# Spiking feed-forward layer with residual over two token sequences

A Trainium2 kernel in raw Bass, and a series of changes to it. Each change is traced through the code, then its result is given.

Five engine queues run side by side, ordered by hand-written semaphore waits. SP loads `x` pieces into `x_sb[b]` and weight pairs into `w_sb`; ACT, with DVE for the first 128 columns of chunk 0, turns the first-layer weights into `table_hidden`, and PE multiplies them chunk by chunk with `w2_sb` into `ps_table`. DVE totals the positive part of `x` per block, PE accumulates the totals in `ps_turn`, and DVE compares them with thresholds to find the tokens that spike. The row for a token without spikes is summed partly by DVE in `idle_part` (`BY_HAND` chunks) and partly by PE in four 32-partition strips of `ps_idle`; DVE and Pool then add it to `x_sb` piece by piece, and SP stores each piece once its `idle_added[b][q]` rises. Pool scatters the spike rows after `idle_stored[b]` is full, and a branch taken when `redo > 1` handles the remaining cases.

## The inputs

The reference program's inputs, by name, type and shape:

~~~text
x: float32 [2, 2048, 512]
cond_1024: float32 [2, 512]
L0_ffn_w1: float32 [512, 2048]
L0_ffn_b1: float32 [2048]
L0_ffn_w2: float32 [2048, 512]
L0_ffn_b2: float32 [512]
~~~

## The kernel

This version passes the check below. Parts that the changes do not touch are left out, as marked.

~~~python
from contextlib import ExitStack
import numpy as np
import concourse.bass as bass
from concourse import mybir
ALU = mybir.AluOpType
ACT = mybir.ActivationFunctionType
AXIS = mybir.AxisListType
F32 = mybir.dt.float32
BF16 = mybir.dt.bfloat16
I32 = mybir.dt.int32
P = 128
DT = 0.001
PER_DT = float(np.float32(1.0 / float(np.float32(DT))))
def spike_ffn(nc, x, x_turned, cond, cond_cols, w1, w_pairs, b1_cols, b2, out):
    B, S, D = x.shape
    F = w1.shape[1]
    BLK = S // P
    DC = D // P
    FC = F // P
    NE = B * DC
    ROWS = B * S
    XQ = 4
    TQ = BLK // XQ
    XH = 8
    TH = BLK // XH
    WQ = 4
    STRIP = 32
    STRIPS = P // STRIP
    BY_HAND = 5
    WARM = 8
    FAR = 4.0 * ROWS
    NOT_FIRST = 1024.0
    assert BLK == 16 and D == 512 and B == 2 and F == 2048
    x_blk = x.rearrange("b (p t) d -> b p t d", t=BLK)
    out_blk = out.rearrange("b (p t) d -> b p t d", t=BLK)
    out_rows = out.rearrange("b s d -> (b s) d")
    x_rows = x.rearrange("b s d -> (b s) d")
    x_sixteen = x_turned.rearrange("b d (k t) -> (b d k) t", t=BLK)
    def piece(q):
        return slice(q * TQ, (q + 1) * TQ)
    with ExitStack() as ctx:
        def sb(name, shape, dt=F32):
            return ctx.enter_context(nc.sbuf_tensor(name, shape, dt))
        def sem(name):
            return ctx.enter_context(nc.semaphore(name))
        def psum(name):
            return ctx.enter_context(nc.psum_tensor(name, [P, 512], F32))
        x_sb = [sb(f"x_sb{b}", [P, BLK, D]) for b in range(B)]
        w_sb = sb("w_sb", [P, FC, 2, D])
        w1_sb = sb("w1_sb", [P, DC, F])
        total_two = [sb(f"total_two{b}", [P, TH, D]) for b in range(B)]
        total = [sb(f"total{b}", [P, D]) for b in range(B)]
        block_sum = sb("block_sum", [P, B, DC, P + 1])
        under = [sb(f"under{b}", [P, DC, P]) for b in range(B)]
        idle_part = sb("idle_part", [P, D])
        idle_base = sb("idle_base", [P, D])
        idle_row = sb("idle_row", [P, D])
        b2_row = sb("b2_row", [P, D])
        weigh = sb("weigh", [P, 7 * P], BF16)
        same = sb("same", [P, D], BF16)
        hot = sb("hot", [P, NE, P])
        spk_t = sb("spk_t", [P, DC, P])
        ident = sb("ident", [P, P])
        upper = sb("upper", [P, P])
        up_to = sb("up_to", [P, P])
        ones = sb("ones", [P, P])
        token_keep = sb("token_keep", [P, DC * BLK], BF16)
        b1_col = sb("b1_col", [P, FC])
        relu_b1 = sb("relu_b1", [P, FC])
        minus_relu_b1 = sb("minus_relu_b1", [P, FC])
        start_c = sb("start_c", [P, NE])
        goal = sb("goal", [P, 2, NE])
        half_ulp = sb("half_ulp", [P, 2, NE])
        start_t = sb("start_t", [P, 2, NE])
        below = sb("below", [P, 2, NE])
        theta_p = sb("theta_p", [P, 2, NE])
        theta_q = sb("theta_q", [P, 2, NE])
        theta_c = sb("theta_c", [P, 2, NE])
        theta = sb("theta", [P, 2, NE])
        theta_sum = sb("theta_sum", [P, 2, NE])
        part_i = sb("part_i", [P, 1], I32)
        strip_i = sb("strip_i", [P, 1], I32)
        strip_first = sb("strip_first", [P, 1])
        slot_i = sb("slot_i", [P, P], I32)
        slot_name = sb("slot_name", [P, P])
        sixteen_i = sb("sixteen_i", [P, NE], I32)
        sixteen_f = sb("sixteen_f", [P, NE])
        blocks_under = sb("blocks_under", [P, NE])
        sum_at = sb("sum_at", [P, NE])
        sixteen_at = sb("sixteen_at", [P, NE], I32)
        some = sb("some", [P, NE])
        valid = sb("valid", [P, NE])
# ... lines 93 to 105 left out
        not_single = sb("not_single", [P, NE])
        to_single = sb("to_single", [P, NE], I32)
        none_far = sb("none_far", [P, 1])
        from_general = sb("from_general", [P, 1], I32)
        general_x = sb("general_x", [P, D])
        to_general = sb("to_general", [P, 1], I32)
        over_two = sb("over_two", [P, NE])
        under_zero = sb("under_zero", [P, NE])
# ... lines 114 to 118 left out
        redo_f = sb("redo_f", [P, 1])
        redo_i = sb("redo_i", [P, 1], I32)
        table_hidden = w_sb[:, :, 0, :]
        w2_sb = w_sb[:, :, 1, :]
        hidden = [w_sb[:, m // 4, 0, m % 4 * P:(m % 4 + 1) * P] for m in range(FC)]
        table_row = [w_sb[:, 4 + c, 0, :] for c in range(DC)]
        new_row = w_sb[:, 8, 0, :]
# ... lines 126 to 133 left out
        own_floor = again[:, 8, :]
        own_near = again[:, 9, :].bitcast(I32)
        own_spk = again[:, 10, :]
        own_row = again[:, 11, :]
        own_rate = again[:, 12, :]
        own_at = sb("own_at", [P, 1])
        own_at_i = sb("own_at_i", [P, 1], I32)
        own_token = sb("own_token", [P, 1])
        is_last = sb("is_last", [P, 1])
# ... lines 143 to 151 left out
        ps_checks = ps_table[DC - 1]
        x_in = [[sem(f"x_in{b}_{h}") for h in range(XH)] for b in range(B)]
        w_in = [sem(f"w_in{m}") for m in range(FC)]
        w2_first_in = sem("w2_first_in")
        w1_in = [sem(f"w1_in{i}") for i in range(WQ)]
        start_in = sem("start_in")
        b1_in = sem("b1_in")
        b2_in = sem("b2_in")
        const_ready = sem("const_ready")
        ones_ready = sem("ones_ready")
        pool_step = sem("pool_step")
        dve_step = sem("dve_step")
        act_step = sem("act_step")
        scaled_ready = sem("scaled_ready")
        b1_ready = sem("b1_ready")
        relu_b1_ready = sem("relu_b1_ready")
        first_columns_ready = sem("first_columns_ready")
        table_hidden_ready = sem("table_hidden_ready")
        table_summed = sem("table_summed")
        table_rows_ready = sem("table_rows_ready")
        totals_ready = sem("totals_ready")
        totals_summed = sem("totals_summed")
        blocks_compared = sem("blocks_compared")
        sums_ready = sem("sums_ready")
        idle_part_cleared = sem("idle_part_cleared")
        b2_first_in = sem("b2_first_in")
        idle_part_ready = sem("idle_part_ready")
        sixteen_listed = sem("sixteen_listed")
        sixteen_got = [sem(f"sixteen_got{b}") for b in range(B)]
        token_ready = sem("token_ready")
        token_spread = sem("token_spread")
        met_counted = sem("met_counted")
        leads_ready = sem("leads_ready")
        leads_before = sem("leads_before")
        slot_ready = sem("slot_ready")
        hot_ready = sem("hot_ready")
        slots_found = sem("slots_found")
        singles_listed = sem("singles_listed")
        general_listed = sem("general_listed")
        general_got = sem("general_got")
        odd_ready = sem("odd_ready")
        checks_summed = sem("checks_summed")
        redo_ready = sem("redo_ready")
        strip_first_ready = sem("strip_first_ready")
        strips_summed = sem("strips_summed")
        strips_copied = sem("strips_copied")
        idle_summed = sem("idle_summed")
        idle_copied = sem("idle_copied")
        reading_psum = sem("reading_psum")
        idle_added = [[sem(f"idle_added{b}_{q}") for q in range(XQ)] for b in range(B)]
        idle_stored = [sem(f"idle_stored{b}") for b in range(B)]
        spk_ready = sem("spk_ready")
        hidden_summed = sem("hidden_summed")
        hidden_ready = sem("hidden_ready")
        out_summed = sem("out_summed")
        row_ready = sem("row_ready")
# ... lines 208 to 223 left out
        def over(ap, n):
            return ap.rearrange("p (t o) -> p t o", o=1).to_broadcast([P, ap.shape[1], n])
        def along(ap, m):
            return ap.rearrange("p (o k) -> p o k", o=1).to_broadcast([P, m, ap.shape[1]])
        def own(b):
            return slice(b * DC, (b + 1) * DC)
        def redo_count(eng):
            return eng.value_load(redo_i[0:1, 0:1], min_val=1, max_val=BLK + 1)
        block = ctx.enter_context(nc.Block())
        @block.sync
        def _(sp):
            def load_pair(m):
                sp.dma_start(w_sb[:, m, :, :], w_pairs[m * P:(m + 1) * P, :, :]).then_inc(w_in[m], 16)
            def load_x(h):
                b, half = h // XH, h % XH
                tokens = slice(half * TH, (half + 1) * TH)
                sp.dma_start(x_sb[b][:, tokens, :], x_blk[b, :, tokens, :]).then_inc(x_in[b][half], 16)
            sp.dma_start(w_sb[:, 0, 0, :], w_pairs[0:P, 0, :]).then_inc(w_in[0], 16)
            sp.dma_start(w_sb[:, 0, 1, :], w_pairs[0:P, 1, :]).then_inc(w2_first_in, 16)
            load_pair(1)
            sp.dma_start(start_c[:, :], cond_cols).then_inc(start_in, 16)
            load_x(0)
            load_pair(2)
            load_x(1)
            for m in range(3, 8):
                load_pair(m)
                load_x(2 * m - 4)
                if m < 7:
                    load_x(2 * m - 3)
            load_pair(8)
            load_x(11)
            load_x(12)
            load_pair(9)
            for h in range(13, B * XH):
                load_x(h)
            for m in range(10, FC):
                load_pair(m)
            sp.dma_start(b2_row[:, :], b2.rearrange("(o d) -> o d", o=1).to_broadcast([P, D])).then_inc(b2_in, 16)
            for i in range(WQ):
                part = slice(i * (F // WQ), (i + 1) * (F // WQ))
                sp.dma_start(w1_sb[:, :, part], w1.rearrange("(c p) f -> p c f", p=P)[:, :, part]).then_inc(w1_in[i], 16)
            def store_idle(b, q):
                sp.wait_ge(idle_added[b][q], 1)
                sp.dma_start(out_blk[b, :, piece(q), :], x_sb[b][:, piece(q), :]).then_inc(idle_stored[b], 16)
            for b, q in ((0, 0), (0, 2), (0, 3), (0, 1), (1, 3), (1, 0), (1, 1), (1, 2)):
                store_idle(b, q)
            for b in range(B):
                sp.wait_ge(idle_stored[b], 16 * XQ)
            sp.wait_ge(singles_scattered, 16 * NE)
            sp.wait_ge(general_scattered, 16)
        @block.gpsimd
        def _(pool):
            steps = [0]
            def chain(ins):
                steps[0] += 1
                ins.then_inc(pool_step, 1)
                pool.wait_ge(pool_step, steps[0])
            chain(pool.memset(ones[:, :], 1.0))
            pool.sem_inc(ones_ready, 1)
            chain(pool.memset(ident[:, :], 0.0))
            chain(pool.memset(weigh[:, :], NOT_FIRST))
            pool.iota(part_i[:, :], pattern=[[1, 1]], base=0, channel_multiplier=1).then_inc(const_ready, 1)
            pool.iota(slot_i[:, :], pattern=[[1, P]], base=1, channel_multiplier=0).then_inc(const_ready, 1)
            pool.iota(sixteen_i[:, :], pattern=[[P * P, NE]], base=0, channel_multiplier=P).then_inc(const_ready, 1)
            pool.affine_select(out=up_to[:, :], in_=ones[:, :], compare_op=ALU.is_ge, fill=0.0, base=0,
                               pattern=[[1, P]], channel_multiplier=-1).then_inc(const_ready, 1)
            pool.wait_ge(first_columns_ready, 1)
            pool.affine_select(out=ident[:, :], in_=ident[:, :], compare_op=ALU.not_equal, fill=1.0, base=0,
                               pattern=[[-1, P]], channel_multiplier=1).then_inc(const_ready, 1)
            pool.affine_select(out=upper[:, :], in_=ones[:, :], compare_op=ALU.is_gt, fill=0.0, base=0,
                               pattern=[[1, P]], channel_multiplier=-1).then_inc(const_ready, 1)
            pool.affine_select(out=weigh[:, :], in_=weigh[:, :], compare_op=ALU.is_gt, fill=1.0, base=3 * P,
                               pattern=[[-1, 7 * P]], channel_multiplier=1).then_inc(const_ready, 1)
            last_row = pool.to_reg(ROWS - 1)
            for b in range(B):
                pool.wait_ge(sixteen_listed, b + 1)
                for c in range(DC):
                    col = b * DC + c
                    pool.indirect_dma_start(out=rates[:, col, :], out_offset=None, in_=x_sixteen,
                                            in_offset=bass.IndirectOffsetOnAxis(ap=sixteen_at[:, col:col + 1], axis=0)
                                            ).then_inc(sixteen_got[b], 16)
            def add_row(to, row):
                pool.indirect_dma_start(out=out_rows, out_offset=bass.IndirectOffsetOnAxis(ap=to, axis=0),
                                        in_=row, in_offset=None, bounds_check=last_row, oob_is_err=False,
                                        compute_op=ALU.add).then_inc(singles_scattered, 16)
            def add_idle(b, begin, end):
                for t in range(begin, end):
                    last = pool.tensor_tensor(x_sb[b][:, t, :], x_sb[b][:, t, :], idle_row[:, :], ALU.add)
                    if t % TQ == TQ - 1:
                        last.then_inc(idle_added[b][t // TQ], 1)
            pool.wait_ge(idle_copied, 1)
            pool.wait_ge(reading_psum, 1)
            add_idle(0, 12, 15)
            pool.wait_ge(reading_psum, 2)
            add_idle(0, 15, 16)
            add_idle(1, 12, 13)
            pool.wait_ge(reading_psum, 3)
            add_idle(1, 13, 16)
            add_idle(1, 8, 12)
            pool.wait_ge(singles_listed, 1)
            for b in range(B):
                if b == 1:
                    pool.wait_ge(general_listed, 1)
                    pool.indirect_dma_start(out=general_x[:, :], out_offset=None, in_=x_rows,
                                            in_offset=bass.IndirectOffsetOnAxis(ap=from_general[:, :], axis=0)
                                            ).then_inc(general_got, 16)
                pool.wait_ge(idle_stored[b], 16 * XQ)
                for c in range(DC):
                    col = b * DC + c
                    pool.wait_ge(table_rows_ready, c + 1)
                    add_row(to_single[:, col:col + 1], table_row[c])
            pool.wait_ge(redo_ready, 1)
            redo = redo_count(pool)
            pool.wait_ge(row_ready, 1)
            pool.indirect_dma_start(out=out_rows, out_offset=bass.IndirectOffsetOnAxis(ap=to_general[:, :], axis=0),
                                    in_=new_row, in_offset=None, bounds_check=last_row, oob_is_err=False
                                    ).then_inc(general_scattered, 16)
            with pool.If(redo > 1):
                pool.wait_ge(singles_scattered, 16 * NE)
                pool.wait_ge(general_scattered, 16)
                pool.dma_start(own_init, cond.rearrange("(o b) d -> o b d", o=1).to_broadcast([P, B, D])).then_inc(
# ... lines 345 to 363 left out
        def _(act):
            steps = [0]
            def chain(ins):
                steps[0] += 1
                ins.then_inc(act_step, 1)
                act.wait_ge(act_step, steps[0])
            act.dma_start(b1_col[:, :], b1_cols).then_inc(b1_in, 16)
            def table_chunk(m, part):
                act.wait_ge(w_in[m], 16)
                weights = table_hidden[:, m, part]
                chain(act.activation(weights, weights, ACT.Relu, bias=b1_col[:, m:m + 1], scale=PER_DT))
                act.activation(weights, weights, ACT.Identity, bias=minus_relu_b1[:, m:m + 1]).then_inc(table_hidden_ready, 1)
            def copy_sums(b):
                act.wait_ge(blocks_compared, b + 1)
                act.activation(block_sum[:, b, :, 1:P + 1], ps_turn[:, :].rearrange("p (c k) -> p c k", c=DC),
                               ACT.Copy).then_inc(sums_ready, 1)
# ... lines 380 to 384 left out
            for c in range(1, DC):
                table_chunk(0, slice(c * P, (c + 1) * P))
            for half in range(2):
                table_chunk(1, slice(half * 2 * P, (half + 1) * 2 * P))
            for m in range(2, FC):
                table_chunk(m, slice(0, D))
                if m == 6:
                    copy_sums(0)
# ... lines 393 to 398 left out
            def relu_hidden(m, summed, count, ready):
                act.wait_ge(summed, count)
                act.activation(hidden[m], ps_hidden[m % 2][:, 0:P], ACT.Relu,
                               bias=b1_col[:, m:m + 1], scale=PER_DT).then_inc(ready, 1)
            for m in range(FC):
                relu_hidden(m, hidden_summed, m + 1, hidden_ready)
                if 1 <= m <= DC:
# ... lines 406 to 408 left out
            with act.If(redo > 1):
                for b in range(B):
                    with act.Fori(1, redo) as tile:
                        act.wait_ge(again_spk_turned, tile + b * BLK)
                        act.activation(spk_t[:, :, :], ps_small[:, :].rearrange("p (c k) -> p c k", c=DC),
                                       ACT.Copy).then_inc(again_spk_copied, 1)
                        for m in range(FC):
                            relu_hidden(m, again_hidden_summed, tile * FC + (b * BLK * FC - FC + m + 1),
                                        again_hidden_ready)
                    act.sem_inc(passed, 1)
# ... lines 419 to 421 left out
        def _(dve):
            steps = [0]
            def chain(ins):
                steps[0] += 1
                ins.then_inc(dve_step, 1)
                dve.wait_ge(dve_step, steps[0])
# ... lines 428 to 434 left out
            def first_columns():
                dve.wait_ge(b1_in, 16)
                dve.tensor_scalar(minus_relu_b1[:, :], b1_col[:, :], -1.0, 0.0, ALU.mult, ALU.min).then_inc(b1_ready, 1)
                dve.wait_ge(w_in[0], 16)
                weights = table_hidden[:, 0, 0:P]
                chain(dve.tensor_scalar(weights, weights, PER_DT, b1_col[:, 0:1], ALU.mult, ALU.add))
                dve.wait_ge(b1_ready, 1)
                dve.tensor_scalar(weights, weights, 0.0, minus_relu_b1[:, 0:1], ALU.max, ALU.add).then_inc(
                    first_columns_ready, 1)
            def idle_by_hand(m):
                if m == 0:
                    dve.wait_ge(relu_b1_ready, 1)
                    dve.wait_ge(b2_first_in, 16)
                dve.wait_ge(w_in[m] if m > 0 else w2_first_in, 16)
                step = dve.scalar_tensor_tensor(out=idle_part[:, :], in0=w2_sb[:, m, :], scalar=relu_b1[:, m:m + 1],
                                                in1=idle_part[:, :], op0=ALU.mult, op1=ALU.add)
                if m < BY_HAND - 1:
                    chain(step)
                else:
                    step.then_inc(idle_part_ready, 1)
            def rise_levels():
# ... lines 456 to 463 left out
                for guess in (theta_q, theta_p):
                    chain(dve.tensor_tensor(theta_c[:, :, :], guess[:, :, :], start_t[:, :, :], ALU.add))
                    chain(dve.tensor_tensor(theta_c[:, :, :], theta_c[:, :, :], goal[:, :, :], ALU.is_ge))
                    chain(dve.copy_predicated(theta[:, :, :], theta_c[:, :, :].bitcast(I32), guess[:, :, :]))
                chain(dve.tensor_scalar(theta_sum[:, :, :], theta[:, :, :], PER_DT, None, ALU.mult))
                chain(dve.tensor_scalar(some[:, :], theta[:, 0, :], 0.0, None, ALU.is_gt))
            def names():
                dve.wait_ge(const_ready, 3)
                chain(dve.tensor_copy(slot_name[:, :], slot_i[:, :]))
                chain(dve.tensor_copy(sixteen_f[:, :], sixteen_i[:, :]))
                chain(dve.tensor_scalar(strip_i[:, :], part_i[:, :], STRIP - 1, None, ALU.bitwise_and))
                dve.tensor_scalar(strip_first[:, :], strip_i[:, :], 0.0, None, ALU.is_equal).then_inc(strip_first_ready, 1)
            def block_totals(b, begin, end):
                for h in range(begin, end):
                    dve.wait_ge(x_in[b][h], 16)
                    tokens = x_sb[b][:, h * TH:(h + 1) * TH, :]
                    if h == 0:
                        chain(dve.tensor_scalar(total_two[b][:, :, :], tokens, 0.0, None, ALU.max))
                    else:
                        chain(dve.scalar_tensor_tensor(out=total_two[b][:, :, :], in0=tokens, scalar=0.0,
                                                       in1=total_two[b][:, :, :], op0=ALU.max, op1=ALU.add))
                if end == XH:
                    dve.tensor_tensor(total[b][:, :], total_two[b][:, 0, :], total_two[b][:, 1, :], ALU.add).then_inc(
                        totals_ready, 1)
            def find_blocks(b):
                mine = own(b)
                dve.wait_ge(totals_summed, b + 1)
                chain(dve.tensor_tensor(under[b][:, :, :], ps_turn[:, :].rearrange("p (c k) -> p c k", c=DC),
                                        over(theta_sum[:, 0, mine], P), ALU.is_lt))
                dve.sem_inc(blocks_compared, 1)
                chain(dve.tensor_reduce(blocks_under[:, mine], under[b][:, :, :], AXIS.X, ALU.add))
                dve.scalar_tensor_tensor(out=sixteen_at[:, mine], in0=blocks_under[:, mine], scalar=float(P - 1),
                                         in1=sixteen_f[:, mine], op0=ALU.min, op1=ALU.add).then_inc(sixteen_listed, 1)
            def find_bases(b):
                mine = own(b)
                dve.wait_ge(sums_ready, b + 1)
                chain(dve.scalar_tensor_tensor(out=valid[:, mine], in0=blocks_under[:, mine], scalar=P - 0.5,
                                               in1=some[:, mine], op0=ALU.is_lt, op1=ALU.mult))
                chain(dve.scalar_tensor_tensor(out=under[b][:, :, :], in0=under[b][:, :, :], scalar=DT,
                                               in1=block_sum[:, b, :, 1:P + 1], op0=ALU.mult, op1=ALU.mult))
                dve.tensor_scalar(far[:, mine], valid[:, mine], -FAR, FAR + 1.0 + b * S, ALU.mult, ALU.add)
                chain(dve.tensor_reduce(sum_at[:, mine], under[b][:, :, :], AXIS.X, ALU.max))
                chain(dve.scalar_tensor_tensor(out=token_base[:, mine], in0=blocks_under[:, mine], scalar=float(BLK),
                                               in1=far[:, mine], op0=ALU.mult, op1=ALU.add))
            def find_tokens(b):
                mine = own(b)
                flat = rates[:, mine, :].rearrange("p e t -> p (e t)")
                dve.wait_ge(sixteen_got[b], 16 * DC)
                chain(dve.tensor_scalar(flat, flat, 0.0, DT, ALU.max, ALU.mult))
                chain(dve.tensor_tensor_scan(climb[:, mine, :].rearrange("p e t -> p (e t)"), token_keep[:, :], flat, 0.0,
                                             ALU.mult, ALU.add))
                chain(dve.tensor_tensor(climb[:, mine, :], climb[:, mine, :], over(sum_at[:, mine], BLK), ALU.add))
                chain(dve.tensor_tensor(under_16[:, mine, :], climb[:, mine, :], over(theta[:, 0, mine], BLK), ALU.is_lt))
                chain(dve.tensor_reduce(tokens_under[:, mine], under_16[:, mine, :], AXIS.X, ALU.add))
                chain(dve.scalar_tensor_tensor(out=token[:, mine], in0=tokens_under[:, mine], scalar=BLK - 1.0,
                                               in1=token_base[:, mine], op0=ALU.min, op1=ALU.add))
                dve.sem_inc(token_ready, 1)
            def count_met(b):
                dve.wait_ge(token_spread, b + 1)
                dve.wait_ge(const_ready, 7)
                if b == B - 1:
                    dve.sem_inc(reading_psum, 1)
                for c in range(DC):
                    col = b * DC + c
                    chain(dve.scalar_tensor_tensor(out=same[:, :], in0=ps_spread[b][:, :], scalar=token[:, col:col + 1],
                                                   in1=weigh[:, (3 - c) * P:(7 - c) * P], op0=ALU.is_equal, op1=ALU.mult,
                                                   accum_out=met[:, col:col + 1]))
                dve.sem_inc(met_counted, 1)
# ... lines 532 to 539 left out
            def find_slots(b):
                mine = own(b)
                dve.wait_ge(leads_before, b + 1)
                chain(dve.scalar_tensor_tensor(out=slot[:, mine], in0=leads_run[:, mine], scalar=ps_small[:, b:b + 1],
                                               in1=leads[:, mine], op0=ALU.add, op1=ALU.mult))
                chain(dve.tensor_tensor(hot[:, mine, :], over(slot[:, mine], P), along(slot_name[:, :], DC), ALU.is_equal))
                dve.sem_inc(hot_ready, 1)
            def list_singles():
                chain(dve.tensor_tensor(single[:, :], is_first[:, :], leads[:, :], ALU.subtract))
                chain(dve.tensor_scalar(not_single[:, :], single[:, :], -FAR, FAR - 1.0, ALU.mult, ALU.add))
                dve.tensor_tensor(to_single[:, :], token[:, :], not_single[:, :], ALU.add).then_inc(singles_listed, 1)
            def first_spikes():
                dve.wait_ge(slots_found, 1)
                chain(dve.tensor_tensor(spk_t[:, :, :], over(token[:, own(0)], P), along(ps_slots[:, 0:P], DC), ALU.is_equal))
            def second_spikes():
                dve.wait_ge(slots_found, 2)
                for c in range(DC):
                    last = dve.scalar_tensor_tensor(out=spk_t[:, c, :], in0=ps_slots[:, P:2 * P],
                                                    scalar=token[:, DC + c:DC + c + 1], in1=spk_t[:, c, :],
                                                    op0=ALU.is_equal, op1=ALU.add)
                    if c < DC - 1:
                        last.then_inc(dve_step, 1)
                steps[0] += DC - 1
                last.then_inc(spk_ready, 1)
            def find_odd():
                dve.tensor_tensor(over_two[:, :].rearrange("p (b c) -> p b c", b=B), block_sum[:, :, :, P],
                                  theta_sum[:, 1, :].rearrange("p (b c) -> p b c", b=B), ALU.is_ge)
                chain(dve.tensor_scalar(under_zero[:, :], start_c[:, :], 0.0, None, ALU.is_lt))
                chain(dve.tensor_tensor(over_two[:, :], over_two[:, :], under_zero[:, :], ALU.add))
                chain(dve.tensor_reduce(checks[:, 1:2], over_two[:, :], AXIS.X, ALU.add))
            def count_crowd():
                chain(dve.tensor_tensor(checks[:, 0:1], leads_run[:, DC - 1:DC], leads_run[:, NE - 1:NE], ALU.add))
                dve.sem_inc(odd_ready, 1)
# ... lines 573 to 581 left out
            def judge():
                dve.wait_ge(checks_summed, 1)
                chain(dve.tensor_scalar(crowd[:, :], ps_checks[:, 0:1], P + 0.5, None, ALU.is_gt))
                chain(dve.tensor_tensor(redo_f[:, :], ps_checks[:, 1:2], crowd[:, :], ALU.add))
                chain(dve.tensor_scalar(redo_f[:, :], redo_f[:, :], 0.5, float(BLK), ALU.is_gt, ALU.mult))
                dve.tensor_scalar(redo_i[:, :], redo_f[:, :], 1.0, None, ALU.add).then_inc(redo_ready, 1)
            def add_idle(b, begin, end):
                dve.wait_ge(idle_copied, 1)
                tokens = x_sb[b][:, begin:end, :]
                last = dve.tensor_tensor(tokens, tokens, along(ps_idle[:, :], end - begin), ALU.add)
                if end % TQ == 0:
                    last.then_inc(idle_added[b][end // TQ - 1], 1)
            first_columns()
            idle_by_hand(0)
            idle_by_hand(1)
            rise_levels()
            names()
            block_totals(0, 0, 2)
            idle_by_hand(2)
            block_totals(0, 2, 4)
            idle_by_hand(3)
            block_totals(0, 4, 6)
            idle_by_hand(4)
            block_totals(0, 6, XH)
            block_totals(1, 0, 1)
            find_blocks(0)
            block_totals(1, 1, 4)
            find_bases(0)
            block_totals(1, 4, XH)
            find_blocks(1)
            find_tokens(0)
            find_bases(1)
            count_met(0)
            find_leads(0)
            dve.wait_ge(idle_copied, 1)
            dve.sem_inc(reading_psum, 1)
            add_idle(0, 0, 4)
            add_idle(0, 8, 12)
            find_tokens(1)
            find_slots(0)
            count_met(1)
            find_leads(1)
            first_spikes()
            find_slots(1)
            dve.sem_inc(reading_psum, 1)
            add_idle(0, 4, 8)
            second_spikes()
            add_idle(1, 0, 4)
            add_idle(1, 4, 8)
            list_singles()
            list_general()
            find_odd()
            count_crowd()
            judge()
            dve.wait_ge(general_got, 16)
            dve.wait_ge(b2_in, 16)
            chain(dve.tensor_tensor(general_x[:, :], general_x[:, :], b2_row[:, :], ALU.add))
            dve.wait_ge(out_summed, 1)
            dve.tensor_tensor(new_row, ps_out[:, :], general_x[:, :], ALU.add).then_inc(row_ready, 1)
            def loop_chain(ins):
                ins.then_inc(loop_step, 1)
                dve.wait_ge(loop_step, 1)
                dve.sem_clear(loop_step)
            def round_down(to, sums):
                loop_chain(dve.tensor_copy(own_near, sums))
                loop_chain(dve.tensor_tensor(to, own_near, sums, ALU.is_gt))
                loop_chain(dve.tensor_tensor(to, own_near, to, ALU.subtract))
            def again_spikes(b, tile):
                dve.sem_inc(again_at_ready, 1)
                dve.wait_ge(again_got, tile * 16 + b * BLK * 16)
                loop_chain(dve.tensor_scalar(own_rate, own_x, 0.0, DT, ALU.max, ALU.mult))
# ... lines 653 to 697 left out
        def _(pe):
            def parts_ready(m, end):
                if m == 0:
                    return end - 1
                return DC - 1 + (end + 1) // 2 if m == 1 else DC + m
            def table_part(m, begin, end):
                if m == 0 and end == 1:
                    pe.wait_ge(first_columns_ready, 1)
                else:
                    pe.wait_ge(table_hidden_ready, parts_ready(m, end))
                if m == 0:
                    pe.wait_ge(w2_first_in, 16)
                for c in range(begin, end):
                    last = pe.matmul(ps_table[c][:, :], table_hidden[:, m, c * P:(c + 1) * P], w2_sb[:, m, :],
                                     start=(m == 0), stop=(m == FC - 1))
                if end == DC:
                    last.then_inc(table_summed, 1)
            def table_chunk(m):
                table_part(m, 0, DC)
            def add_strips(begin, end):
                pe.wait_ge(relu_b1_ready, 1)
                for k in range(begin, end):
                    m = BY_HAND + k
                    strip = slice(k % STRIPS * STRIP, (k % STRIPS + 1) * STRIP)
                    if m < FC:
                        pe.wait_ge(w_in[m], 16)
                        pe.matmul(ps_idle[strip, :], relu_b1[:, m:m + 1].to_broadcast([P, STRIP]), w2_sb[:, m, :],
                                  start=(k < STRIPS), stop=(m > FC - STRIPS))
                    else:
                        pe.wait_ge(idle_part_ready, 1)
                        pe.matmul(ps_idle[strip, :], ones[:, 0:STRIP], idle_part[:, :],
                                  start=False, stop=True).then_inc(strips_summed, 1)
            def join_strips():
                pe.wait_ge(strips_copied, 1)
                pe.wait_ge(strip_first_ready, 1)
                pe.matmul(ps_idle[:, :], strip_first[:, 0:1].to_broadcast([P, P]), idle_base[:, :],
                          start=True, stop=True).then_inc(idle_summed, 1)
            def sum_totals(b):
                pe.wait_ge(totals_ready, b + 1)
                if b > 0:
                    pe.wait_ge(sums_ready, b)
                else:
                    pe.wait_ge(const_ready, 4)
                for c in range(DC):
                    last = pe.matmul(ps_turn[:, c * P:(c + 1) * P], total[b][:, c * P:(c + 1) * P], up_to[:, :],
                                     start=True, stop=True)
                last.then_inc(totals_summed, 1)
            def spread_tokens(b):
                pe.wait_ge(token_ready, b + 1)
                if b == 0:
                    pe.wait_ge(const_ready, 5)
                else:
                    pe.wait_ge(sums_ready, B)
                for c in range(DC):
                    col = b * DC + c
                    last = pe.transpose(ps_spread[b][:, c * P:(c + 1) * P], token[:, col:col + 1].to_broadcast([P, P]), ident[:, :])
                last.then_inc(token_spread, 1)
            def count_leads(b):
                pe.wait_ge(leads_ready, b + 1)
                pe.wait_ge(const_ready, 6)
                last = pe.matmul(ps_small[:, b:b + 1], upper[:, :], leads_run[:, (b + 1) * DC - 1:(b + 1) * DC],
                                 start=True, stop=(b == 0))
                if b > 0:
                    last = pe.matmul(ps_small[:, b:b + 1], ones[:, :], leads_run[:, DC - 1:DC], start=False, stop=True)
                last.then_inc(leads_before, 1)
            def sum_checks():
                pe.wait_ge(odd_ready, 1)
                pe.wait_ge(table_rows_ready, DC)
                pe.matmul(ps_checks[:, 0:2], ones[:, :], checks[:, :], start=True, stop=True).then_inc(checks_summed, 1)
            def find_slots(b):
                pe.wait_ge(hot_ready, b + 1)
                if b == 0:
                    pe.wait_ge(met_counted, 1)
                for c in range(DC):
                    col = b * DC + c
                    last = pe.matmul(ps_slots[:, b * P:(b + 1) * P], token[:, col:col + 1].to_broadcast([P, P]),
                                     hot[:, col, :], start=(c == 0), stop=(c == DC - 1))
                last.then_inc(slots_found, 1)
            def first_layer(ready, base):
                for m in range(FC):
                    if m >= 2:
                        pe.wait_ge(ready, base + m - 1)
                    for c in range(DC):
                        last = pe.matmul(ps_hidden[m % 2][:, 0:P], w1_sb[:, c, m * P:(m + 1) * P],
                                         spk_t[:, c, :], start=(c == 0), stop=(c == DC - 1))
                    yield last
            def second_layer(ready, base):
                for m in range(FC):
                    pe.wait_ge(ready, base + m + 1)
                    last = pe.matmul(ps_out[:, :], hidden[m], w2_sb[:, m, :], start=(m == 0), stop=(m == FC - 1))
                return last
            pe.wait_ge(ones_ready, 1)
            for _ in range(WARM):
                pe.matmul(ps_small[:, 0:P], ones[:, :], ones[:, :], start=True, stop=True)
            for c in range(DC):
                table_part(0, c, c + 1)
            table_part(1, 0, 2)
            table_part(1, 2, DC)
            for m in range(2, 6):
                table_chunk(m)
            sum_totals(0)
            for m in range(6, 9):
                table_chunk(m)
            add_strips(0, 4)
            table_chunk(9)
            sum_totals(1)
            table_part(10, 0, 3)
            spread_tokens(0)
            table_part(10, 3, DC)
            table_part(11, 0, 1)
            add_strips(4, FC - BY_HAND + 1)
            table_part(11, 1, 2)
            join_strips()
            table_part(11, 2, 3)
            count_leads(0)
            table_part(11, 3, DC)
            table_part(12, 0, DC)
            table_part(13, 0, 2)
            spread_tokens(1)
            table_part(13, 2, 3)
            find_slots(0)
            table_part(13, 3, DC)
            table_part(14, 0, 2)
            count_leads(1)
            table_part(14, 2, DC)
            find_slots(1)
            table_chunk(15)
            pe.wait_ge(spk_ready, 1)
            for i in range(WQ):
                pe.wait_ge(w1_in[i], 16)
            for last in first_layer(hidden_ready, 0):
                last.then_inc(hidden_summed, 1)
            sum_checks()
            second_layer(hidden_ready, 0).then_inc(out_summed, 1)
            pe.wait_ge(redo_ready, 1)
            redo = redo_count(pe)
            with pe.If(redo > 1):
                pe.wait_ge(row_ready, 1)
                for b in range(B):
                    for c in range(DC):
                        pe.transpose(ps_turn[:, c * P:(c + 1) * P], block_sum[:, b, c, 0:P], ident[:, :])
                    for c in range(DC):
                        last = pe.transpose(ps_met[:, c * P:(c + 1) * P], block_sum[:, b, c, 1:P + 1], ident[:, :])
                    last.then_inc(again_turned, 1)
                    with pe.Fori(1, redo) as tile:
                        pe.wait_ge(again_spk_ready, tile + b * BLK)
                        for c in range(DC):
                            last = pe.transpose(ps_small[:, c * P:(c + 1) * P], own_spk[:, c * P:(c + 1) * P], ident[:, :])
                        last.then_inc(again_spk_turned, 1)
                        pe.wait_ge(again_spk_copied, tile + b * BLK)
                        base = tile * FC + (b * BLK * FC - FC)
                        for last in first_layer(again_hidden_ready, base):
                            last.then_inc(again_hidden_summed, 1)
# ... lines 851 to 854 left out
def kernel(**inputs):
# ... lines 856 to 860 left out
    B, S, D = x.shape
# ... lines 862 to 872 left out
    for name, value in layouts.items():
        a = np.ascontiguousarray(value)
        arrays[f"in_{name}"] = a
        args.append(nc.dram_tensor(f"in_{name}", a.shape, mybir.dt.from_np(a.dtype), kind="ExternalInput").ap())
    out = nc.dram_tensor("out", (B, S, D), mybir.dt.float32, kind="ExternalOutput").ap()
# ... lines 878 to 881 left out
~~~

## The check

Each version is built for the chip and then run in the instruction-level simulator with its race detector on. The run must end, and the outputs must be finite and agree with the reference within bounds. A version can fail by a data race (a PSUM bank conflict among them), a semaphore race, a deadlock, NaN or inf, wrong values, a read of memory that it has not written, or a refusal by the build. The simulator fills memory that was never written with NaN and refuses most reads of bytes that still belong to an earlier tile.

## Change 1, to the kernel above

~~~diff
--- before.py
+++ after.py
@@ -737,7 +737,7 @@
                 if b > 0:
                     pe.wait_ge(sums_ready, b)
                 else:
-                    pe.wait_ge(const_ready, 4)
+                    pe.wait_ge(const_ready, 5)
                 for c in range(DC):
                     last = pe.matmul(ps_turn[:, c * P:(c + 1) * P], total[b][:, c * P:(c + 1) * P], up_to[:, :],
                                      start=True, stop=True)
@@ -745,7 +745,7 @@
             def spread_tokens(b):
                 pe.wait_ge(token_ready, b + 1)
                 if b == 0:
-                    pe.wait_ge(const_ready, 5)
+                    pe.wait_ge(const_ready, 6)
                 else:
                     pe.wait_ge(sums_ready, B)
                 for c in range(DC):
~~~

The change raises two waits on `const_ready` by one, from 4 to 5 in `sum_totals(0)` and from 5 to 6 in `spread_tokens(0)`. Two things are to be checked: whether the Pool instructions counted up to 5 and 6 include the writes of `up_to` and `ident` that the two functions read, and whether `first_columns_ready`, for which Pool waits between them, rises without any later PE work.

Pool raises `const_ready` in this sequence: three iotas bring it to 3, the `affine_select` into `up_to` to 4, into `ident` to 5, into `upper` to 6, into `weigh` to 7. The Trainium skill's GPSIMD Engine Reference says that a core starts an instruction when its share of the one before is finished, and that an instruction completes when all eight cores are done. A count of 5 therefore covers `up_to`, which `sum_totals(0)` reads, and a count of 6 covers `ident`, which `spread_tokens(0)` reads.

Between the fourth and fifth increments stands `pool.wait_ge(first_columns_ready, 1)`. DVE raises that semaphore at the end of `first_columns()`, whose waits are for the loads counted by `b1_in` and `w_in[0]` and for DVE's own `dve_step` and `b1_ready`. PE itself waits for `first_columns_ready` in `table_part(0, 0, 1)`, ahead of `sum_totals(0)`, so Pool's gate is open by then. `ident`, `upper` and `weigh` follow with no wait between them, and `sixteen_listed` is waited for after `weigh`. Counts 5 and 6 are reached without later PE work.

Verdict: it passes the check.

Result: the version passed the check.

## Change 2, to the kernel above

~~~diff
--- before.py
+++ after.py
@@ -265,7 +265,7 @@
             def store_idle(b, q):
                 sp.wait_ge(idle_added[b][q], 1)
                 sp.dma_start(out_blk[b, :, piece(q), :], x_sb[b][:, piece(q), :]).then_inc(idle_stored[b], 16)
-            for b, q in ((0, 0), (0, 2), (0, 3), (0, 1), (1, 3), (1, 0), (1, 1), (1, 2)):
+            for b, q in ((0, 0), (0, 3), (0, 1), (0, 2), (1, 3), (1, 0), (1, 1), (1, 2)):
                 store_idle(b, q)
             for b in range(B):
                 sp.wait_ge(idle_stored[b], 16 * XQ)
~~~

The change reorders the stores of batch 0 on the SP queue, so that piece 3 is stored second and piece 2 last. Two things are to be checked: whether every `idle_added[b][q]` rises without depending on a store that SP issues after waiting for it, and whether the eight `store_idle` calls still cover each piece once, so that `idle_stored[b]` reaches `16 * XQ`.

DVE adds pieces 0, 2 and 1 of batch 0 by `add_idle(0, 0, 4)`, `add_idle(0, 8, 12)` and `add_idle(0, 4, 8)`; each call waits for `idle_copied` and raises its own `idle_added[0][q]`. Pool adds tokens 12 to 15 and raises `idle_added[0][3]` at t = 15, after `reading_psum` reaches 2 in DVE's `count_met(1)`. Pool's waits on `idle_stored[b]` stand after its last `add_idle`. DVE's `general_got`, whose gather follows Pool's wait on `idle_stored[0]`, is waited for after DVE's last `add_idle`. The order 0, 3, 1, 2 on SP can delay a store, but the four increments come whichever store is issued first.

The tuple now lists (0,0), (0,3), (0,1), (0,2), (1,3), (1,0), (1,1), (1,2): four distinct pieces per batch. Each store still waits for its own `idle_added[b][q]`, reads only `piece(q)` and adds 16, so `idle_stored[b]` ends at 4 × 16 = 64. Pool and SP both wait for the full `16 * XQ`, a total that does not depend on which store completes first.

Verdict: it passes the check.

Result: the version passed the check.

## Change 3, to the kernel above

~~~diff
--- before.py
+++ after.py
@@ -181,6 +181,8 @@
         token_ready = sem("token_ready")
         token_spread = sem("token_spread")
         met_counted = sem("met_counted")
+        levels_ready = sem("levels_ready")
+        signs_summed = sem("signs_summed")
         leads_ready = sem("leads_ready")
         leads_before = sem("leads_before")
         slot_ready = sem("slot_ready")
@@ -254,9 +256,11 @@
             load_x(11)
             load_x(12)
             load_pair(9)
-            for h in range(13, B * XH):
-                load_x(h)
-            for m in range(10, FC):
+            load_x(13)
+            load_pair(10)
+            load_x(14)
+            load_x(15)
+            for m in range(11, FC):
                 load_pair(m)
             sp.dma_start(b2_row[:, :], b2.rearrange("(o d) -> o d", o=1).to_broadcast([P, D])).then_inc(b2_in, 16)
             for i in range(WQ):
~~~

The change allocates two semaphores, `levels_ready` and `signs_summed`, and moves the load of weight pair 10 between those of x pieces 13 and 14. Two things are to be checked: whether every x piece and weight pair is still loaded once and counted on its own `x_in` or `w_in` semaphore, and whether the kernel's semaphores, with the two added, still fit the core's supply.

SP loads x pieces 0 and 1, then in the loop over m = 3 to 7 pieces 2 to 10, then 11 and 12. The changed lines issue 13, 14 and 15 singly, which completes sixteen. Chunk 0 arrives in two halves on `w_in[0]` and `w2_first_in`; pairs 1 to 9 come as before, pair 10 now follows piece 13, and `range(11, FC)` gives 11 to 15. `load_x` counts on `x_in[b][half]` and `load_pair` on `w_in[m]`, one semaphore per transfer, so a wait for 16 means that very transfer whatever the issue order. All the loads precede SP's first wait, in `store_idle`, so moving one holds up no issue.

The printed `sem` calls, with comprehensions counted out (16 in `x_in`, 16 in `w_in`, 8 in `idle_added`, and so on), make 97. `levels_ready` and `signs_summed` make 99. The Trainium skill's overview gives a NeuronCore 256 semaphores, leaving 157 for the sixteen lines marked as left out after `row_ready` and for any that the runtime reserves. The diff gives the two new names neither an increment nor a wait, so they order nothing.

Verdict: it passes the check.

Result: the version passed the check.

## Change 4, to the kernel above

~~~diff
--- before.py
+++ after.py
@@ -26,7 +26,7 @@
     WQ = 4
     STRIP = 32
     STRIPS = P // STRIP
-    BY_HAND = 5
+    BY_HAND = 9
     WARM = 8
     FAR = 4.0 * ROWS
     NOT_FIRST = 1024.0
~~~

The change raises `BY_HAND` from 5 to 9 and leaves every call of `idle_by_hand` and `add_strips` as it was. Two things are to be checked: whether the chunks summed into `idle_part` and those that `add_strips` multiplies into `ps_idle` together cover all `FC` chunks once, and whether `idle_part_ready` is raised before the PE matmul that waits for it.

DVE's calls are `idle_by_hand(0)` to `idle_by_hand(4)`, so `idle_part` takes chunks 0 to 4. In `add_strips`, `m = BY_HAND + k`: the call `add_strips(0, 4)` takes m = 9 to 12, each opening its strip, and `add_strips(4, FC - BY_HAND + 1)`, now `(4, 8)`, takes 13, 14, 15 and then m = 16, the `else` matmul on `idle_part`. Chunks 5 to 8 are in neither sum. That would spoil the values, but the `else` matmul comes first.

That matmul waits for `idle_part_ready` to reach 1. `idle_by_hand` raises it when m is at least `BY_HAND - 1`, now 8; calls 0 to 4 all take `chain(step)`, and the count stays 0. PE parks inside `add_strips(4, 8)`. The same matmul would raise `strips_summed`, and `join_strips()` and `count_leads(0)` lie behind it on PE, so `strips_summed`, `idle_summed` and `leads_before` stay at 0. DVE's `find_slots(0)` needs `leads_before` at 1, and its last `idle_by_hand` call is already past, so nothing on its queue can release PE. The run cannot end.

Verdict: it deadlocks.

Result: the version deadlocked.

~~~text
DeadlockException: Deadlock detected!
simulate(): machine quiescent with 25 timeline(s) still parked — deadlock:
  core 0 I-1218: parked on DeviceAcquire { device: Engine { engine: PE, component: WAIT_STAGE }, role: OTHER, parts: DeviceParts { mask: 65535, mode: 0 } }
  core 0 I-1218: parked on SemWait { wait: SyncWait { sync_type: semaphore, id: 158, ant_name: Some("idle_part_ready"), wait_mode: sem_ge_imm, wait_value: Some(1), wait_reg: None }, receive_overhead_ns: 29 }
  core 0 I-1220: parked on DeviceAcquire { device: Engine { engine: PE, component: WAIT_STAGE }, role: OTHER, parts: DeviceParts { mask: 65535, mode: 0 } }
  core 0 I-1222: parked on DeviceAcquire { device: Engine { engine: PE, component: WAIT_STAGE }, role: OTHER, parts: DeviceParts { mask: 65535, mode: 0 } }
[cut]
~~~
